# A change to a kernel

A Trainium2 kernel in Tile for eight cores. Each change is traced through the code before it is run; then its result is given, and at the end why.

## The inputs

From the reference program:

~~~python
kernel_name = 'mk_recurrent_d1_jaxref_r8_dd72ae'
~~~

The reference program's inputs, by name, type and shape, before any split over the cores:

~~~text
L0_attn_x: bfloat16 [4, 256, 512]
L0_attn_wq: bfloat16 [512, 512]
L0_attn_wk: bfloat16 [512, 16]
L0_attn_wv: bfloat16 [512, 16]
L0_attn_wo: bfloat16 [512, 512]
L0_ffn_w1: bfloat16 [1376, 512]
L0_ffn_w3: bfloat16 [1376, 512]
L0_ffn_w2: bfloat16 [512, 1376]
L0_ffn_lora_A1: bfloat16 [16, 512]
L0_ffn_lora_B1: bfloat16 [1376, 16]
L0_ffn_lora_A3: bfloat16 [16, 512]
L0_ffn_lora_B3: bfloat16 [1376, 16]
L0_ffn_lora_A2: bfloat16 [16, 1376]
L0_ffn_lora_B2: bfloat16 [512, 16]
~~~

## The kernel

This version passes the check below.

~~~python
import numpy as np
import ml_dtypes
from concourse import mybir, bass
from concourse.libnrt import PhysicalAddress, get_dma_mask_from_physical, logical_to_physical_core_id
ACT = mybir.ActivationFunctionType
ALU = mybir.AluOpType
AX = mybir.AxisListType
f32 = mybir.dt.float32
bf = mybir.dt.bfloat16
QUAD = ("core_b", "hbm")
ALL = [list(range(8))]
POOL = mybir.EngineType.Pool
PE, ACTE, DVE = mybir.EngineType.PE, mybir.EngineType.Activation, mybir.EngineType.DVE
BIG = 1e30
NORM_LIMIT = 256.0
def input_shard_spec():
    return {
        "L0_attn_x": ("core_a", None, None),
        "L0_ffn_w1": (QUAD, None),
        "L0_ffn_w3": (QUAD, None),
        "L0_ffn_w2": (None, QUAD),
        "L0_ffn_lora_B1": (QUAD, None),
        "L0_ffn_lora_B3": (QUAD, None),
        "L0_ffn_lora_A2": (None, QUAD),
    }
def _peer(arm, rank):
    node = arm.node_id_4
    logical = arm.logical - arm.logical % 8 + rank
    phys = logical_to_physical_core_id(logical, node)
    pa = PhysicalAddress.from_phys(phys, node_id=node)
    return pa.pnc, pa.rid, get_dma_mask_from_physical(arm.pa.phys, phys)
def _mask(arm, src, dst):
    base = arm.logical - arm.logical % 8
    node = arm.node_id_4
    return get_dma_mask_from_physical(logical_to_physical_core_id(base + src, node), logical_to_physical_core_id(base + dst, node))
def _constants():
    ident = np.eye(128, dtype=np.float32)
    key = np.arange(128)
    kpos = 2 * (key % 64) + key // 64
    masks = [(kpos[:, None] <= (2 * np.arange(64) + t)[None, :]).astype(np.float32) for t in range(2)]
    blk = (key[:, None] // 16 == np.arange(8)[None, :]).astype(np.float32)
    quarter = np.full((128, 1), 0.25, np.float32)
    one = np.ones((128, 1), np.float32)
    cst = np.concatenate([ident] + masks + [blk, quarter, one], axis=1).astype(ml_dtypes.bfloat16)
    par = ((key // 16) % 2).astype(np.float32)
    parf = np.stack([1 - par, par], axis=1).astype(np.float32)
    return np.concatenate([cst, parf.view(ml_dtypes.bfloat16)], axis=1)
def kernel(tc, ins, outs):
    nc = tc.nc
    x = ins["L0_attn_x"]
    wq, wk, wv, wo = (ins["L0_attn_" + n] for n in ("wq", "wk", "wv", "wo"))
    w1, w3, w2 = (ins["L0_ffn_" + n] for n in ("w1", "w3", "w2"))
    A1, B1, A3, B3, A2, B2 = (ins["L0_ffn_lora_" + n] for n in ("A1", "B1", "A3", "B3", "A2", "B2"))
    out = outs[0]
    cst_d = nc.inline_tensor(_constants(), name="cst")
    with (
        tc.sbuf_pool(name="sb", bufs=1) as sb,
        tc.sbuf_pool(name="wk", bufs=3) as wkp,
        tc.psum_pool(name="psS", bufs=2) as psS,
        tc.psum_pool(name="psB", bufs=4) as psB,
        tc.manual_schedule(engines={PE, ACTE, DVE, POOL}),
    ):
        def T(shape, dt=bf, name=None):
            return sb.tile(shape, dt, name=name)
        def PB(dt=f32):
            return psB.tile([128, 512 if dt == f32 else 1024], dt, name="pb")
        xg = x[:, :, :].rearrange("b (p t) d -> p b t d", t=2)
        x_sb = T([128, 4, 512], name="x_sb")
        cst = T([128, 270], name="cst_sb")
        wk_sb = T([128, 4, 16], name="wk_sb")
        wv_sb = T([128, 4, 16], name="wv_sb")
        wq_sb = T([128, 4, 512], name="wq_sb")
        wo_sb = T([128, 4, 512], name="wo_sb")
        wm = [T([86, 4, 512], name=f"w{i}m") for i in (1, 3)]
        w2_sb = T([128, 4, 344], name="w2_sb")
        A13 = T([128, 512], name="A13")
        A2_sb = T([16, 344], name="A2_sb")
        B13 = [T([86, 64], name=f"B{i}s") for i in (1, 3)]
        B2_sb = T([128, 4, 16], name="B2_sb")
        half = T([128, 4], f32, name="half")
        warm = T([128, 512], name="warm")
        eps = T([128, 1], f32, name="eps")
        oall = [T([128, 8, 256], name=f"oall{h}") for h in range(2)]
        yrv = [T([128, 512], name=f"yrv{k}") for k in range(3)]
        va = T([128, 2, 17], name="va")
        P1 = [T([128, 16, 128], name=f"P1{jp}") for jp in range(2)]
        nc.vector.memset(warm[:], 0.0)
        nc.sync.dma_start(out=x_sb[:, 0:2, :], in_=xg[:, 0])
        nc.scalar.dma_start(out=wm[0][:, 0:2, :], in_=w1[0:172, :].rearrange("(c p) d -> p c d", p=86))
        nc.sync.dma_start(out=cst[:], in_=cst_d[:])
        nc.scalar.dma_start(out=wm[0][:, 2:4, :], in_=w1[172:344, :].rearrange("(c p) d -> p c d", p=86))
        nc.sync.dma_start(out=x_sb[:, 2:4, :], in_=xg[:, 1])
        for i, B in enumerate((B1, B3)):
            nc.gpsimd.dma_start(out=B13[i][:], in_=B[:, :].rearrange("(p c) r -> p (c r)", c=4))
        for i, A in enumerate((A1, A3)):
            for g in range(2):
                nc.gpsimd.dma_start(out=A13[64 * i + 32 * g:64 * i + 32 * g + 16, :], in_=A[:, :])
        nc.scalar.dma_start(out=wm[1][:], in_=w3[:, :].rearrange("(c p) d -> p c d", p=86))
        nc.scalar.dma_start(out=wk_sb[:], in_=wk[:, :].rearrange("(p c) d -> p c d", c=4))
        nc.sync.dma_start(out=wv_sb[:], in_=wv[:, :].rearrange("(p c) d -> p c d", c=4))
        nc.sync.dma_start(out=wq_sb[:], in_=wq[:, :].rearrange("(p c) d -> p c d", c=4))
        nc.sync.dma_start(out=w2_sb[:], in_=w2[:, :].rearrange("(c p) h -> p c h", p=128))
        nc.gpsimd.memset(half[:], -0.5)
        nc.sync.dma_start(out=wo_sb[:], in_=wo[:, :].rearrange("(c p) d -> p c d", p=128))
        ident = cst[:, 0:128]
        blk = cst[:, 256:264]
        quarter, one = cst[:, 264:265], cst[:, 265:266]
        par = cst[:, 266:270].bitcast(f32)
        def warmup(n):
            pw = PB()
            for _ in range(n):
                nc.tensor.matmul(pw[:], warm[:, 0:128], warm[:], start=True, stop=True)
        warmup(8)
        own = nc.tensor.partition_id() % 4
        bat = (own // 2) * 2
        own_v = nc.vector.partition_id() % 4
        par_v = own_v % 2
        bat_v = (own_v // 2) * 2
        expz = T([128, 1], name="expz")
        nc.scalar.activation(expz[:], warm[:, 0:1], ACT.Exp)
        st = T([128, 4, 6], f32, name="st")
        mv = T([128, 4, 2], f32, name="mv")
        rs = T([128, 2, 4], f32, name="rs")
        xn = T([128, 4, 512], name="xn")
        xT = T([128, 4, 4, 128], name="xT")
        wkr = T([128, 4, 8, 16], name="wkr")
        sums = T([128, 4], f32, name="sums")
        junk = T([128, 512], name="junk")
        def stats():
            for s in range(3):
                nc.vector.bn_stats(st[:, s, :], x_sb[:, s, :])
                if s == 1:
                    for q in range(2):
                        nc.vector.bn_aggr(mv[:, q, :], st[:, q, :])
                    nc.vector.tensor_scalar(rs[:, 0, 0:2], mv[:, 0:2, 1], 1e-5, None, op0=ALU.add)
                    nc.gpsimd.tensor_tensor(rs[:, 1, 0:2], rs[:, 0, 0:2], half[:, 0:2], op=ALU.pow)
            nc.scalar.activation(junk[:], x_sb[:, 3, :], ACT.Copy, accum_out=sums[:, 0:1])
            nc.scalar.activation(junk[:], x_sb[:, 3, :], ACT.Square, accum_out=sums[:, 1:2])
            nc.vector.bn_aggr(mv[:, 2, :], st[:, 2, :])
            nc.vector.tensor_scalar(mv[:, 3, 0:1], sums[:, 0:1], 1.0 / 512, None, op0=ALU.mult)
            nc.vector.tensor_tensor(sums[:, 2:3], mv[:, 3, 0:1], mv[:, 3, 0:1], op=ALU.mult)
            nc.vector.scalar_tensor_tensor(mv[:, 3, 1:2], sums[:, 1:2], 1.0 / 512, sums[:, 2:3], op0=ALU.mult, op1=ALU.subtract)
            nc.vector.tensor_scalar(rs[:, 0, 2:4], mv[:, 2:4, 1], 0.0, 1e-5, op0=ALU.max, op1=ALU.add)
            nc.gpsimd.tensor_tensor(rs[:, 1, 2:4], rs[:, 0, 2:4], half[:, 2:4], op=ALU.pow)
        def norm(s):
            nc.vector.tensor_scalar(xn[:, s, :], x_sb[:, s, :], mv[:, s, 0:1], rs[:, 1, s:s + 1], op0=ALU.subtract, op1=ALU.mult)
        def flip(s):
            pt = PB(bf)
            for c in range(4):
                nc.tensor.transpose(pt[:, c * 128:(c + 1) * 128], xn[:, s, c::4], ident)
            ptv = pt[:, 0:512].rearrange("p (c t) -> p c t", c=4)
            if s % 2:
                nc.scalar.copy(xT[:, s, :, :], ptv)
            else:
                nc.vector.tensor_copy(xT[:, s, :, :], ptv)
        BT = T([128, 344], name="BT")
        B2T = T([16, 512], name="B2T")
        wT = [T([128, 4, 344], name=f"wT{i}") for i in range(2)]
        def bflip():
            pb = PB(bf)
            for i in range(2):
                for c in range(4):
                    nc.tensor.transpose(pb[32 * i:32 * i + 16, c * 86:c * 86 + 86], B13[i][:, c * 16:c * 16 + 16], ident[0:86, 0:86], tile_position=(0, 32 * i))
            for i in range(2):
                for g in range(2):
                    r, o = 32 * i, 64 * i + 32 * g
                    nc.scalar.activation(BT[o:o + 16, :].rearrange("r (p c) -> r c p", c=4), pb[r:r + 16, 0:344].rearrange("r (c p) -> r c p", c=4), ACT.Copy, scale=2.0)
        def b2flip():
            pb = PB(bf)
            for c in range(4):
                nc.tensor.transpose(pb[0:16, c * 128:c * 128 + 128], B2_sb[:, c, :], ident)
            nc.scalar.activation(B2T[:], pb[0:16, 0:512], ACT.Copy, scale=2.0)
        def wflip(i, c0):
            p = [PB(), PB()]
            for g in range(2):
                r = slice(64 * i + 32 * g, 64 * i + 32 * g + 16)
                nc.tensor.matmul(p[g][:, 0:344], A13[r, c0 + g::4], BT[r, :], start=True, stop=False, tile_position=(r.start, 0))
            for g in range(2):
                for t in range(4):
                    nc.tensor.matmul(p[g][:, t * 86:t * 86 + 86], wm[i][:, t, c0 + g::4], ident[0:86, 0:86], start=False, stop=t == 3)
                if g and i:
                    nc.vector.tensor_copy(wT[i][:, c0 + g, :], p[g][:, 0:344])
                else:
                    nc.scalar.copy(wT[i][:, c0 + g, :], p[g][:, 0:344])
        HT = ((0, 128), (128, 128), (256, 88))
        w2T = [T([hn, 512], name=f"w2T{h0}") for h0, hn in HT]
        def w2flip(i):
            h0, hn = HT[i]
            p = PB()
            nc.tensor.matmul(p[0:hn, :], A2_sb[:, h0:h0 + hn], B2T[:], start=True, stop=False)
            for c in range(4):
                nc.tensor.matmul(p[0:hn, c * 128:(c + 1) * 128], w2_sb[:, c, h0:h0 + hn], ident, start=False, stop=c == 3)
            if i == 1:
                nc.scalar.activation(w2T[i][:], p[0:hn, :], ACT.Copy, scale=0.5)
            else:
                nc.vector.tensor_scalar(w2T[i][:], p[0:hn, :], 0.5, None, op0=ALU.mult)
        stats()
        nc.gpsimd.dma_start(out=A2_sb[:], in_=A2[:, :])
        nc.gpsimd.dma_start(out=B2_sb[:], in_=B2[:, :].rearrange("(c p) r -> p c r", p=128))
        bflip()
        wflip(0, 0)
        norm(0)
        norm(1)
        wflip(0, 2)
        flip(0)
        norm(2)
        flip(1)
        norm(3)
        wflip(1, 0)
        nc.vector.tensor_copy(wkr[:], wk_sb[:].unsqueeze(2).to_broadcast([128, 4, 8, 16]))
        flip(2)
        flip(3)
        nc.gpsimd.memset(va[:, :, 16:17], 1.0)
        for t in P1:
            nc.gpsimd.memset(t[:, :, 0:64], 0.0)
        for t in oall:
            nc.gpsimd.memset(t[:], 0.0)
        wflip(1, 2)
        def keys(kt, c):
            return xT[:, bass.ds(bat, 2), c, kt * 64:kt * 64 + 64]
        pk, pv = PB(), PB()
        for kt in range(2):
            for c in range(4):
                nc.tensor.matmul(pk[:, kt * 128:kt * 128 + 128], wkr[:, c].rearrange("p r d -> p (r d)"), keys(kt, c), start=c == 0, stop=c == 3)
        for s in range(4):
            for c in range(4):
                nc.tensor.matmul(pv[:, s * 16:s * 16 + 16], xT[:, s, c, :], wv_sb[:, c, :], start=c == 0, stop=c == 3)
        kk = [T([128, 256], name=f"kk{e}") for e in range(2)]
        for e in range(2):
            nc.vector.tensor_scalar(kk[e][:], pk[:, 0:256], par[:, e:e + 1], None, op0=ALU.mult)
        for kt in range(2):
            for t in range(2):
                nc.vector.tensor_copy(va[64 * t:64 * t + 64, kt, 0:16], pv[64 * kt:64 * kt + 64, bass.ds((bat_v + t) * 16, 16)])
        pq = PB()
        for m in range(4):
            for c in range(4):
                nc.tensor.matmul(pq[:, m * 128:(m + 1) * 128], wq_sb[:, c, m * 128:(m + 1) * 128], xT[:, bass.ds(own, 1), c, :].rearrange("p o t -> p (o t)"), start=c == 0, stop=c == 3)
        qT = T([128, 4, 128], name="qT")
        nc.scalar.copy(qT[:], pq[:].rearrange("p (m q) -> p m q", m=4))
        tri = cst[:, 128:256]
        P0 = {}
        def scores0(e, jp):
            s = psS.tile([128, 2, 512], f32, name="s")
            for jj in range(2):
                r = slice(32 * (jp * 2 + jj), 32 * (jp * 2 + jj) + 32)
                nc.tensor.matmul(s[:, jj, :], kk[e][r, 0:128], qT[r, :, :], start=True, stop=True, tile_position=(r.start, 0))
            p = T([128, 8, 128], name=f"P0{e}{jp}")
            nc.scalar.activation(p[:].rearrange("p (j m) q -> p j (m q)", j=2), s[:], ACT.Exp, scale=0.25)
            nc.vector.tensor_tensor(p[:, :, 0:64], p[:, :, 0:64], tri[:, bass.ds(par_v * 64, 64)].unsqueeze(1).to_broadcast([128, 8, 64]), op=ALU.mult)
            P0[e, jp] = p
        def scores1(jp):
            s = psS.tile([128, 2, 512], f32, name="s")
            for e in range(2):
                for jj in range(2):
                    r = slice(32 * (jp * 2 + jj), 32 * (jp * 2 + jj) + 32)
                    nc.tensor.matmul(s[:, jj, e * 256:e * 256 + 256], kk[e][r, 128:256], qT[r, :, 64:128], start=True, stop=True, tile_position=(r.start, 0))
            p = P1[jp]
            nc.scalar.activation(p[:, :, 64:128].rearrange("p (j m) q -> p j m q", j=2), s[:].rearrange("p j (m q) -> p j m q", q=64), ACT.Exp, scale=0.25)
            nc.vector.tensor_tensor(p[:, :, 64:128], p[:, :, 64:128], tri[:, bass.ds(par_v * 64, 64)].unsqueeze(1).to_broadcast([128, 16, 64]), op=ALU.mult)
        gt, ph = [], {}
        def ffn(i, w):
            h0, hn = HT[i]
            p = PB()
            for c in range(4):
                nc.tensor.matmul(p[0:hn, :], wT[w][:, c, h0:h0 + hn], xT[:, :, c, :], start=c == 0, stop=c == 3)
            ph[i, w] = p
            if w == 0:
                t1 = wkp.tile([128, 512], f32, name="t1")
                u1 = wkp.tile([128, 512], f32, name="u1")
                nc.scalar.activation(t1[0:hn, :], p[0:hn, :], ACT.Tanh, scale=0.5)
                nc.vector.scalar_tensor_tensor(u1[0:hn, :], t1[0:hn, :], 1.0, p[0:hn, :], op0=ALU.add, op1=ALU.mult)
                gt.append(u1)
            else:
                g = T([hn, 512], name=f"g{h0}")
                nc.vector.tensor_tensor(g[:], gt[i][0:hn, :], p[0:hn, :], op=ALU.mult)
                gt[i] = g
        ffn(0, 0)
        scores0(0, 0)
        scores0(0, 1)
        ffn(0, 1)
        scores0(1, 0)
        ffn(1, 0)
        scores0(1, 1)
        ffn(1, 1)
        scores1(0)
        b2flip()
        ffn(2, 0)
        scores1(1)
        ffn(2, 1)
        for i in range(3):
            w2flip(i)
        yp = [T([128, 512], name=f"yp{k}") for k in range(3)]
        with tc.collective(replica_groups=ALL, shared_outs=[t[:] for t in yrv + oall], sems=5) as cc:
            On = T([128, 32, 16], name="On")
            OT = T([128, 4, 128], name="OT")
            rc = T([128, 32], f32, name="rc")
            po = psS.tile([128, 2, 512], f32, name="s")
            py = psS.tile([128, 2, 512], f32, name="s")
            def pv(g):
                for hh in range(16):
                    h = g * 16 + hh
                    m, r8 = h // 8, h % 8
                    j, e = r8 // 2, r8 % 2
                    nc.tensor.matmul(po[:, g, hh * 17:hh * 17 + 17], P0[e, j // 2][:, (j % 2) * 4 + m, :], va[:, 0, :], start=True, stop=False)
                    nc.tensor.matmul(po[:, g, hh * 17:hh * 17 + 17], P1[j // 2][:, (j % 2) * 8 + e * 4 + m, :], va[:, 1, :], start=False, stop=True)
                pov = po[:, g, 0:272].rearrange("p (h d) -> p h d", d=17)
                hs = slice(g * 16, g * 16 + 16)
                nc.vector.reciprocal(rc[:, hs].unsqueeze(2), pov[:, :, 16:17])
                nc.vector.tensor_tensor(On[:, hs, :], pov[:, :, 0:16], rc[:, hs].unsqueeze(2).to_broadcast([128, 16, 16]), op=ALU.mult)
            def oflip(g):
                p = PB(bf)
                for c in (2 * g, 2 * g + 1):
                    nc.tensor.transpose(p[:, (c % 2) * 128:(c % 2) * 128 + 128], On[:, c * 8:(c + 1) * 8, :].rearrange("p h d -> p (h d)"), ident)
                nc.vector.tensor_copy(OT[:, 2 * g:2 * g + 2, :], p[:, 0:256].rearrange("p (c t) -> p c t", c=2))
            def ypart(k):
                p = PB()
                for i in range(3):
                    nc.tensor.matmul(p[:], gt[i][:, bass.ds(((own + (1 + k)) % 4) * 128, 128)], w2T[i][:], start=i == 0, stop=i == 2)
                nc.scalar.copy(yp[k][:], p[:])
            ypart(0)
            pv(0)
            ypart(1)
            oflip(0)
            pv(1)
            ypart(2)
            oflip(1)
            for i in range(3):
                nc.tensor.matmul(py[:, 0, :], gt[i][:, bass.ds(own * 128, 128)], w2T[i][:], start=i == 0, stop=False)
            for arm in tc.SwitchCoreId([POOL], n=128):
                r = arm.logical % 8
                for k in range(3):
                    pnc, rid, mask = _peer(arm, (r // 4) * 4 + (r % 4 + 1 + k) % 4)
                    cc.remote_dma(yrv[k][:], yp[k][:], remote_sem=cc.sems[k], local_sem=None, pid=pnc, routing_id=rid, dma_engine_mask=mask)
            for arm in tc.SwitchCoreId([POOL], n=128):
                r = arm.logical % 8
                for k in range(3):
                    src = (r // 4) * 4 + (r % 4 - 1 - k) % 4
                    cc.wait_inc(cc.sems[k], bin(_mask(arm, src, r)).count("1"), acquire=[yrv[k][:]])
            ps = PB()
            zs = T([128, 2, 256], f32, name="zs")
            hc = [slice(0, 256), slice(256, 512)]
            for h in range(2):
                for c in range(4):
                    nc.tensor.matmul(ps[:, hc[h]], OT[:, c, :], wo_sb[:, c, hc[h]], start=c == 0, stop=c == 3)
                nc.scalar.activation(zs[:, h, :], ps[:, hc[h]], ACT.Copy, scale=0.5)
                for k in range(3):
                    nc.tensor.matmul(py[:, 0, hc[h]], ident, yrv[k][:, hc[h]], start=False, stop=k == 2 and h == 1)
            ty = T([128, 2, 256], f32, name="ty")
            ay = T([128, 2, 256], f32, name="ay")
            by = T([128, 2, 256], f32, name="by")
            o_sb = [T([128, 256], name=f"o_sb{h}") for h in range(2)]
            for h in range(2):
                nc.scalar.activation(ty[:, h, :], py[:, 0, hc[h]], ACT.Tanh, scale=0.5)
                nc.vector.tensor_tensor(ay[:, h, :], py[:, 0, hc[h]], zs[:, h, :], op=ALU.mult)
                nc.vector.scalar_tensor_tensor(by[:, h, :], ty[:, h, :], 1.0, ay[:, h, :], op0=ALU.add, op1=ALU.mult)
                nc.vector.tensor_tensor(o_sb[h][:], by[:, h, :], x_sb[:, bass.ds(own_v, 1), hc[h]].rearrange("p o d -> p (o d)"), op=ALU.add)
            for arm in tc.SwitchCoreId([POOL], n=128):
                r = arm.logical % 8
                pnc, rid, mask = _peer(arm, 0)
                for h in range(2):
                    cc.remote_dma(oall[h][:, r, :], o_sb[h][:], remote_sem=cc.sems[3 + h], local_sem=None, pid=pnc, routing_id=rid, dma_engine_mask=mask)
            for arm in tc.SwitchCoreId([POOL], n=128):
                r = arm.logical % 8
                if r == 0:
                    tot = sum(bin(_mask(arm, q, 0)).count("1") for q in range(8))
                    for h in range(2):
                        cc.wait_inc(cc.sems[3 + h], tot, acquire=[oall[h][:]])
        og = out[:].rearrange("b (p t) d -> p b t d", t=2)
        for h in range(2):
            for t in range(2):
                (nc.sync, nc.scalar)[t].dma_start(out=og[:, :, t, hc[h]], in_=oall[h][:].rearrange("p (b t) d -> p b t d", t=2)[:, :, t, :])
~~~

## The check

Each version is built for the chip and then run in the instruction-level simulator with its race detector on. The run must end, and the outputs must be finite and agree with the reference within bounds. A version can fail by a data race, a semaphore race, a deadlock, NaN or inf, wrong values, a read of memory that it has not written, or a refusal by the build. The simulator fills memory that was never written with NaN and refuses most reads of bytes that still belong to an earlier tile. Tile gives a tile its slot at its first write; tiles of one tag take their slots in the order in which the code first writes them, while other ready work may be reordered; a deadlock over slots is found when the kernel is built.

## Change 1, to the kernel above

~~~diff
--- before.py
+++ after.py
@@ -75,7 +75,7 @@
         w2_sb = T([128, 4, 344], name="w2_sb")
         A13 = T([128, 512], name="A13")
         A2_sb = T([16, 344], name="A2_sb")
-        B13 = [T([86, 64], name=f"B{i}s") for i in (1, 3)]
+        B13 = [T([86, 80], name=f"B{i}s") for i in (1, 3)]
         B2_sb = T([128, 4, 16], name="B2_sb")
         half = T([128, 4], f32, name="half")
         warm = T([128, 512], name="warm")
@@ -85,18 +85,19 @@
         va = T([128, 2, 17], name="va")
         P1 = [T([128, 16, 128], name=f"P1{jp}") for jp in range(2)]
         nc.vector.memset(warm[:], 0.0)
+        for i in range(2):
+            nc.vector.memset(B13[i][:, 64:80], 0.0)
         nc.sync.dma_start(out=x_sb[:, 0:2, :], in_=xg[:, 0])
-        nc.scalar.dma_start(out=wm[0][:, 0:2, :], in_=w1[0:172, :].rearrange("(c p) d -> p c d", p=86))
+        nc.scalar.dma_start(out=wm[0][:], in_=w1[:, :].rearrange("(c p) d -> p c d", p=86))
         nc.sync.dma_start(out=cst[:], in_=cst_d[:])
-        nc.scalar.dma_start(out=wm[0][:, 2:4, :], in_=w1[172:344, :].rearrange("(c p) d -> p c d", p=86))
         nc.sync.dma_start(out=x_sb[:, 2:4, :], in_=xg[:, 1])
         for i, B in enumerate((B1, B3)):
-            nc.gpsimd.dma_start(out=B13[i][:], in_=B[:, :].rearrange("(p c) r -> p (c r)", c=4))
+            nc.gpsimd.dma_start(out=B13[i][:, 0:64], in_=B[:, :].rearrange("(p c) r -> p (c r)", c=4))
         for i, A in enumerate((A1, A3)):
-            for g in range(2):
-                nc.gpsimd.dma_start(out=A13[64 * i + 32 * g:64 * i + 32 * g + 16, :], in_=A[:, :])
-        nc.scalar.dma_start(out=wm[1][:], in_=w3[:, :].rearrange("(c p) d -> p c d", p=86))
-        nc.scalar.dma_start(out=wk_sb[:], in_=wk[:, :].rearrange("(p c) d -> p c d", c=4))
+            for g, q in enumerate((nc.gpsimd, nc.sync)):
+                q.dma_start(out=A13[64 * i + 32 * g:64 * i + 32 * g + 16, :], in_=A[:, :])
+        nc.sync.dma_start(out=wm[1][:], in_=w3[:, :].rearrange("(c p) d -> p c d", p=86))
+        nc.sync.dma_start(out=wk_sb[:], in_=wk[:, :].rearrange("(p c) d -> p c d", c=4))
         nc.sync.dma_start(out=wv_sb[:], in_=wv[:, :].rearrange("(p c) d -> p c d", c=4))
         nc.sync.dma_start(out=wq_sb[:], in_=wq[:, :].rearrange("(p c) d -> p c d", c=4))
         nc.sync.dma_start(out=w2_sb[:], in_=w2[:, :].rearrange("(c p) h -> p c h", p=128))
@@ -158,13 +159,10 @@
         wT = [T([128, 4, 344], name=f"wT{i}") for i in range(2)]
         def bflip():
             pb = PB(bf)
-            for i in range(2):
-                for c in range(4):
-                    nc.tensor.transpose(pb[32 * i:32 * i + 16, c * 86:c * 86 + 86], B13[i][:, c * 16:c * 16 + 16], ident[0:86, 0:86], tile_position=(0, 32 * i))
-            for i in range(2):
-                for g in range(2):
-                    r, o = 32 * i, 64 * i + 32 * g
-                    nc.scalar.activation(BT[o:o + 16, :].rearrange("r (p c) -> r c p", c=4), pb[r:r + 16, 0:344].rearrange("r (c p) -> r c p", c=4), ACT.Copy, scale=2.0)
+            for c in range(4):
+                for g in range(4):
+                    nc.tensor.transpose(pb[32 * g:32 * g + 32, c * 86:c * 86 + 86], B13[g // 2][:, c * 16:c * 16 + 32], ident[0:86, 0:86], tile_position=(0, 32 * g))
+            nc.scalar.activation(BT[:].rearrange("r (p c) -> r c p", c=4), pb[:, 0:344].rearrange("r (c p) -> r c p", c=4), ACT.Copy, scale=2.0)
         def b2flip():
             pb = PB(bf)
             for c in range(4):
@@ -194,10 +192,10 @@
                 nc.scalar.activation(w2T[i][:], p[0:hn, :], ACT.Copy, scale=0.5)
             else:
                 nc.vector.tensor_scalar(w2T[i][:], p[0:hn, :], 0.5, None, op0=ALU.mult)
+        bflip()
         stats()
         nc.gpsimd.dma_start(out=A2_sb[:], in_=A2[:, :])
         nc.gpsimd.dma_start(out=B2_sb[:], in_=B2[:, :].rearrange("(c p) r -> p c r", p=128))
-        bflip()
         wflip(0, 0)
         norm(0)
         norm(1)
@@ -278,17 +276,18 @@
         scores0(0, 0)
         scores0(0, 1)
         ffn(0, 1)
+        b2flip()
         scores0(1, 0)
         ffn(1, 0)
         scores0(1, 1)
         ffn(1, 1)
         scores1(0)
-        b2flip()
+        w2flip(0)
         ffn(2, 0)
         scores1(1)
         ffn(2, 1)
-        for i in range(3):
-            w2flip(i)
+        w2flip(1)
+        w2flip(2)
         yp = [T([128, 512], name=f"yp{k}") for k in range(3)]
         with tc.collective(replica_groups=ALL, shared_outs=[t[:] for t in yrv + oall], sems=5) as cc:
             On = T([128, 32, 16], name="On")
@@ -316,16 +315,19 @@
                 p = PB()
                 for i in range(3):
                     nc.tensor.matmul(p[:], gt[i][:, bass.ds(((own + (1 + k)) % 4) * 128, 128)], w2T[i][:], start=i == 0, stop=i == 2)
-                nc.scalar.copy(yp[k][:], p[:])
+                if k == 1:
+                    nc.vector.tensor_copy(yp[k][:], p[:])
+                else:
+                    nc.scalar.copy(yp[k][:], p[:])
             ypart(0)
+            ypart(1)
+            ypart(2)
             pv(0)
-            ypart(1)
+            pv(1)
             oflip(0)
-            pv(1)
-            ypart(2)
-            oflip(1)
             for i in range(3):
                 nc.tensor.matmul(py[:, 0, :], gt[i][:, bass.ds(own * 128, 128)], w2T[i][:], start=i == 0, stop=False)
+            oflip(1)
             for arm in tc.SwitchCoreId([POOL], n=128):
                 r = arm.logical % 8
                 for k in range(3):
~~~

### Trace

**Step 1. Hunks in order.**
- `B13` widens from [86, 64] to [86, 80] bf16, which is 128 to 160 bytes per partition, twice.
- Two DVE memsets zero `B13[i][:, 64:80]`.
- The two `wm[0]` loads become one. The `B13` DMA targets columns 0:64. The `A13` copies for g=1 move to `nc.sync`, as do `wm[1]` and `wk_sb`.
- `bflip` becomes 16 transposes of [86, 32] into four column tiles of one psB bank, with one 128-partition ACT evacuation into `BT`.
- `bflip()` is called before `stats()`.
- `b2flip` and `w2flip(0)` move earlier among the scores and ffn calls.
- `ypart(1)` evacuates on DVE. The order of `ypart`, `pv`, `oflip` and the own-block `py` matmuls changes.
- No semaphore, replica group or remote DMA count is altered.

**Step 2. Merged load of `wm[0]`.** The view `w1[:, :].rearrange("(c p) d -> p c d", p=86)` covers 344 = 4*86 rows. Element (p, c) is row 86c+p. Before, `w1[0:172]` gave c=0,1 and `w1[172:344]` gave c=2,3 with the same rows. The bytes are identical, and `wm[1]` uses the same form.

**Step 3. Are all columns of `B13` written before `bflip` reads them?** For c=0 the slice is 0:32, for c=1 16:48, and for c=3 48:80. The last one crosses the DMA edge at 64. Columns 0:64 come from `out=B13[i][:, 0:64]`, a [86, 64] source of 4*16 elements. Columns 64:80 come from `nc.vector.memset(B13[i][:, 64:80], 0.0)` for both i. Both writers precede the read in code and the ranges are disjoint. Tile derives the read-after-write waits on the DVE and the DMA. No unwritten byte enters the PE.

**Step 4. PSUM of `bflip`.** `pb` is [128, 1024] bf16, one 2 KiB bank. The first trips, c=0 with g=0..3, write partitions 0:32, 32:64, 64:96 and 96:128, columns 0:86. A middle trip, c=2 g=1, writes 32:64, columns 172:258. The last, c=3 g=3, writes 96:128, columns 258:344. Together they fill 128 x 344, exactly what `pb[:, 0:344]` reads. The old code wrote only 16 rows of a quadrant; now the wider input slice writes all 32, so the full-height read meets no NaN.

Does a 2-byte transpose put its pairs on other words? Each output starts at byte 172c, a multiple of 4, with unit step and an even count of 86. The Trainium skill states that in that form each element lands at its own address.

Can the four column tiles in one bank conflict? All have row position 0 with K=86; only the column tile differs. The Trainium skill states that different column tiles may access one bank at the same time on disjoint partitions; its restriction is for different row tiles. Position (0, 96) agrees with output partition 96 and M=32, which fits a 32-column tile.

Do the start flags harm anything? They clear bits and not data, and nothing accumulates here.

**Step 5. Values of `BT`.** For tile g, rows 32g to 32g+15 hold `B13[g // 2]` chunk c. `wflip(i, ...)` reads rows 64i+32g' to +16, that is tile 2i+g', and (2i+g')//2 = i. For i=1, g'=1 the rows are 96:112, from `B13[1]`. The permutation `"r (p c) -> r c p"` and `scale=2.0` are kept. Rows 16:32 of each quadrant hold the next chunk or zeros, and `r = slice(64 * i + 32 * g, 64 * i + 32 * g + 16)` never takes them. The ACT read is bf16 from PSUM and the write is bf16 in SBUF, both legal.

**Step 6. `A13` over two queues.** Gpsimd writes rows 0:16 and 64:80; sync writes 32:48 and 96:112. The destinations are disjoint, so completion order between queues does not matter. The `wflip` matmul reads one such block and Tile makes it wait for that writer. Queue changes of `wm[1]` and `wk_sb` alter no destination.

**Step 7. Could `bflip` before `stats` close a cycle?** PE waits for `cst`, the `B13` DMA and the memset. ACT then waits for PE before the two sums of `stats`. The `B13` DMAs stand at the head of the gpsimd stream, ahead of `stats`' POOL `pow`, and wait on nothing from ACT. DVE issues the memsets near its start. All arrows point backward in code.

**Step 8. Moved `b2flip` and `w2flip`.** `b2flip` reads `B2_sb`, whose DMA is issued just after `stats()`, much earlier. `w2flip(0)` reads `A2_sb`, `w2_sb` and `B2T`; `b2flip` now comes before it, after `ffn(0, 1)`. `w2flip(1)` and `w2flip(2)` follow. All three `w2T` exist before `ypart(0)`. Each takes one psB tile and evacuates it at once, on DVE for 0 and 2 and ACT for 1.

With four slots, is any psB tile held by a reader placed after a later allocation that needs its slot? `ffn`'s `p` is last read inside `ffn`; `ph` only keeps a Python reference. `b2flip` and `w2flip` tiles finish inside their own calls. No slot waits on later code.

**Step 9. Tail order.** `ypart(0..2)` take three psB tiles, drained by ACT, DVE, ACT. The DVE copy is fp32 PSUM to bf16 SBUF, legal. `yp[1]` is written before its `cc.remote_dma`, so POOL waits on DVE instead of ACT.

`po` and `py` share tag `s` with two slots. They are first written in the order `pv(0)` then the own-block matmul, after `scores1(0)` and `scores1(1)`, whose readers are in earlier code. `po` lives through `pv(1)` and `py` takes the other slot.

`oflip(0)` uses heads 0..15 from `pv(0)`; `oflip(1)` uses 16..31 from `pv(1)`, called earlier.

Does `oflip(1)` after the open `py` group clear its bits? `oflip`'s `p` is a psB bank and `py[:, 0, :]` is a psS bank, so the zero region is separate. `yrv` is then added with `start=False` as before.

**Step 10. Space.** `B13` grows 64 bytes per partition in all, and no PSUM tag grows; psS 4 banks plus psB 4 banks remain 8.

**Step 11. Forecast.** No fault follows from the traced lines. The riskiest new access is the 128-partition read of `pb`, closed by the 32-column slices of `B13[g // 2][:, c * 16:c * 16 + 32]` with the memset of 64:80. The remaining doubt is the builder's acceptance of column position 96 with K=86. The version is expected to pass.

Verdict before the run: it passes the check (chance of passing: 90 in 100).

### Result

The version passed the check.

## Why change 1 passed

A near version read memory that it had not written, or went out of bounds:

~~~text
concourse.bass_interp.WorkerFailure: Worker process crashed during simulation: 1 (exit code 1), 2 (exit code 1), 3 (exit code 1), 4 (exit code 1), 5 (exit code 1), 6 (exit code 1), 7 (exit code 1), 8 (exit code 1)
Worker 1 raised ValueError: A13_117: access pattern [[16384, 2], [1, 8192]] at element offset 0, with 2-byte elements, spans bytes [0, 16384) of each partition, counted from the tensor's first byte there, but the tensor's bytes there are [0, 1024). On trn2 a run past the end does not wrap into the next partition: it lands on whatever is allocated after the tensor in the same one. Keep the access inside the tensor, or allocate one tensor that covers the whole range
[cut]
~~~

From that version to this one:

~~~diff
--- before.py
+++ after.py
@@ -95,5 +95,6 @@
             nc.gpsimd.dma_start(out=B13[i][:, 0:64], in_=B[:, :].rearrange("(p c) r -> p (c r)", c=4))
         for i, A in enumerate((A1, A3)):
-            nc.gpsimd.dma_start(out=A13[64 * i:64 * i + 64, :].rearrange("(g r) d -> g r d", g=2)[:, 0:16, :], in_=A[:, :].unsqueeze(0).to_broadcast([2, 16, 512]))
+            for g, q in enumerate((nc.gpsimd, nc.sync)):
+                q.dma_start(out=A13[64 * i + 32 * g:64 * i + 32 * g + 16, :], in_=A[:, :])
         nc.sync.dma_start(out=wm[1][:], in_=w3[:, :].rearrange("(c p) d -> p c d", p=86))
         nc.sync.dma_start(out=wk_sb[:], in_=wk[:, :].rearrange("(p c) d -> p c d", c=4))
~~~

The place nearest to failure is how `A13` is filled. Each copy writes `A13[64 * i + 32 * g:64 * i + 32 * g + 16, :]`, so its leading dimension is 16 consecutive partitions and each row is 512 elements. Of these copies the change moves only those for g=1 to `nc.sync`; the destinations 0:16, 32:48, 64:80 and 96:112 stay disjoint.

The near version folded g into one DMA with `rearrange("(g r) d -> g r d", g=2)[:, 0:16, :]`. There g became dim 0, with step 32*512 = 16384 and count 2. The row dimension r became a later step, merged with d into `[1, 8192]`. The message gives exactly `[[16384, 2], [1, 8192]]`: 8192 elements of 2 bytes are 16384 bytes, against the tensor's 1024 bytes per partition. The Trainium skill's DMA page states the rule, that partitions come from dim 0 only and later steps run on inside the partition. The message reports a breach of it.

The other new risk, the 128-partition read of `pb`, does no harm because the 32-column slices fill every row of each quadrant and `nc.vector.memset(B13[i][:, 64:80], 0.0)` covers the part of the c=3 slice 48:80 that the DMA into columns 0:64 does not write.

On a chip. No chip run of this version is shown, and a pass in the simulator leaves that open.

The trace in hindsight. The forecast was right. Steps 3 and 4 decided it: slices 0:32 to 48:80 of `B13` are all written, and 16 transposes fill 128 x 344 of `pb`. Step 6 established the four disjoint `A13` blocks, though it did not test which dimension carries the partitions, the point that failed in the near version. The result settles the doubt left in step 11: the build accepts column position 96 with K=86.

To carry over. When several SBUF row blocks are filled by DMA, check that each destination pattern walks partitions in dim 0 only; folding a block index in front of the row index makes the row dimension a later step, and where it merges with whole rows, as here, it turns them into a run past the tensor's bytes in the partition.
